# Pacing of the Pool engine's row gathers in both edge passes: waits added before each block of indirect DMAs

A Trainium2 kernel in raw Bass, reviewed for correctness before it was run.

## The reference

~~~python
import numpy as np
import jax
import jax.numpy as jnp
def _softmax(x, axis=-1):
    return jax.nn.softmax(x, axis=axis)
def _gelu(x):
    return jax.nn.gelu(x, approximate=True)
def _silu(x):
    return jax.nn.silu(x)
def _sigmoid(x):
    return jax.nn.sigmoid(x)
def _layernorm(x, axis=-1, eps=1e-05):
    m = jnp.mean(x, axis=axis, keepdims=True)
    v = jnp.var(x, axis=axis, keepdims=True)
    return (x - m) / jnp.sqrt(v + eps)
def _scatter_add(tgt, idx, src, axis=0):
    return tgt.at[idx].add(src)
def _segment_sum(src, seg, n):
    return jax.ops.segment_sum(src, seg, n)
kernel_name = 'mk_gnn_preln_d2_gnn_r8_fb43bb'
def setup_inputs(seed: int=0):
    np.random.seed(seed)
    _w = jnp.asarray
    def _rec_inputs():
        import jax
        import jax.numpy as jnp
        _gk = jax.random.key(seed)
        x = -0.000202 + 1 * jax.random.normal(jax.random.fold_in(_gk, 1), (6250, 128), jnp.float32)
        _s = jax.random.randint(jax.random.fold_in(_gk, 2), (50000,), 0, 6250, jnp.int32)
        _d = jax.random.randint(jax.random.fold_in(_gk, 3), (50000,), 0, 6250, jnp.int32)
        _loop = jnp.arange(6250, dtype=jnp.int32)
        src = jnp.concatenate([_s, _d, _loop])
        dst = jnp.concatenate([_d, _s, _loop])
        _o = jnp.argsort(dst, stable=True)
        src = src[_o]
        dst = dst[_o]
        edge_weight = jax.random.uniform(jax.random.fold_in(_gk, 12), (106250,), jnp.float32, 0.0, 0.999998)
        edge_weight1 = jax.random.uniform(jax.random.fold_in(_gk, 13), (106250, 1), jnp.float32, 0.0, 0.999998)
        return (x, src, dst, edge_weight, edge_weight1)
    x, src, dst, edge_weight, edge_weight1 = _rec_inputs()
    def _L0_gnn_setup():
        import jax, jax.numpy as jnp
        import numpy as np
        N_NODES = 6250
        N_EDGES = 80000
        D = 128
        BN_EPS = 1e-05
        NEG_SLOPE = 0.2
        def _gatv2(x, edge_index, edge_attr, Wl, bl, Wr, br, We, att, bias_out):
            src, dst = (edge_index[0], edge_index[1])
            xl = x @ Wl + bl
            xr = x @ Wr + br
            e = edge_attr @ We
            m = xl[src] + xr[dst] + e
            m = jax.nn.leaky_relu(m, NEG_SLOPE)
            logits = m @ att
            n = x.shape[0]
            mx = jax.ops.segment_max(logits, dst, num_segments=n)
            ex = jnp.exp(logits - mx[dst])
            den = jax.ops.segment_sum(ex, dst, num_segments=n)
            alpha = ex / (den[dst] + 1e-16)
            out = jax.ops.segment_sum(xl[src] * alpha[:, None], dst, num_segments=n)
            return out + bias_out
        key = jax.random.key(seed)
        ks = jax.random.split(key, 8)
        s = 1.0 / np.sqrt(D)
        x = jax.random.normal(ks[0], (N_NODES, D), dtype=jnp.float32)
        edge_index = jax.random.randint(ks[1], (2, N_EDGES), 0, N_NODES, dtype=jnp.int32)
        edge_attr = jax.random.uniform(ks[2], (N_EDGES, 1), dtype=jnp.float32)
        Wl = jax.random.normal(ks[3], (D, D), dtype=jnp.float32) * s
        Wr = jax.random.normal(ks[4], (D, D), dtype=jnp.float32) * s
        We = jax.random.normal(ks[5], (1, D), dtype=jnp.float32) * s
        att = jax.random.normal(ks[6], (D,), dtype=jnp.float32) * s
        return {'x': x, 'edge_index': edge_index, 'edge_attr': edge_attr, 'Wl': Wl, 'bl': jnp.zeros((D,), jnp.float32), 'Wr': Wr, 'br': jnp.zeros((D,), jnp.float32), 'We': We, 'att': att, 'bias_out': jnp.zeros((D,), jnp.float32), 'bn_gamma': jnp.ones((D,), jnp.float32), 'bn_beta': jnp.zeros((D,), jnp.float32)}
    _L0_gnn_all = _L0_gnn_setup()
    _L0_gnn_in = {k: v for k, v in _L0_gnn_all.items() if k in ('Wl', 'bl', 'Wr', 'br', 'We', 'att', 'bias_out', 'bn_gamma', 'bn_beta')}
    del _L0_gnn_all
    def _L1_gnn_setup():
        import jax, jax.numpy as jnp
        import numpy as np
        N, E, H = (6250, 100000, 128)
        LN_EPS = 1e-05
        def layer_norm(x, gamma, beta):
            mu = jnp.mean(x, axis=-1, keepdims=True)
            var = jnp.mean((x - mu) ** 2, axis=-1, keepdims=True)
            return (x - mu) * jax.lax.rsqrt(var + LN_EPS) * gamma + beta
        key = jax.random.key(seed)
        ks = jax.random.split(key, 8)
        sc = 1.0 / np.sqrt(2 * H)
        return {'x': jax.random.normal(ks[0], (N, H), dtype=jnp.float32), 'edge_index': jax.random.randint(ks[1], (2, E), 0, N, dtype=jnp.int64), 'edge_weights': jax.random.uniform(ks[2], (E,), dtype=jnp.float32), 'msg_w': jax.random.normal(ks[3], (2 * H, H), dtype=jnp.float32) * sc, 'msg_b': jnp.zeros((H,), jnp.float32), 'msg_g': jnp.ones((H,), jnp.float32), 'msg_beta': jnp.zeros((H,), jnp.float32), 'upd_w': jax.random.normal(ks[4], (2 * H, H), dtype=jnp.float32) * sc, 'upd_b': jnp.zeros((H,), jnp.float32), 'upd_g': jnp.ones((H,), jnp.float32), 'upd_beta': jnp.zeros((H,), jnp.float32), 'gate_w': jax.random.normal(ks[5], (H, 1), dtype=jnp.float32) / np.sqrt(H), 'gate_b': jnp.zeros((1,), jnp.float32)}
    _L1_gnn_all = _L1_gnn_setup()
    _L1_gnn_in = {k: v for k, v in _L1_gnn_all.items() if k in ('msg_w', 'msg_b', 'msg_g', 'msg_beta', 'upd_w', 'upd_b', 'upd_g', 'upd_beta', 'gate_w', 'gate_b')}
    del _L1_gnn_all
    return {'x': x, 'src': src, 'dst': dst, 'edge_weight': edge_weight, 'edge_weight1': edge_weight1, 'L0_gnn_Wl': _L0_gnn_in['Wl'], 'L0_gnn_bl': _L0_gnn_in['bl'], 'L0_gnn_Wr': _L0_gnn_in['Wr'], 'L0_gnn_br': _L0_gnn_in['br'], 'L0_gnn_We': _L0_gnn_in['We'], 'L0_gnn_att': _L0_gnn_in['att'], 'L0_gnn_bias_out': _L0_gnn_in['bias_out'], 'L0_gnn_bn_gamma': _L0_gnn_in['bn_gamma'], 'L0_gnn_bn_beta': _L0_gnn_in['bn_beta'], 'L1_gnn_msg_w': _L1_gnn_in['msg_w'], 'L1_gnn_msg_b': _L1_gnn_in['msg_b'], 'L1_gnn_msg_g': _L1_gnn_in['msg_g'], 'L1_gnn_msg_beta': _L1_gnn_in['msg_beta'], 'L1_gnn_upd_w': _L1_gnn_in['upd_w'], 'L1_gnn_upd_b': _L1_gnn_in['upd_b'], 'L1_gnn_upd_g': _L1_gnn_in['upd_g'], 'L1_gnn_upd_beta': _L1_gnn_in['upd_beta'], 'L1_gnn_gate_w': _L1_gnn_in['gate_w'], 'L1_gnn_gate_b': _L1_gnn_in['gate_b']}
def reference(x, src, dst, edge_weight, edge_weight1, L0_gnn_Wl, L0_gnn_bl, L0_gnn_Wr, L0_gnn_br, L0_gnn_We, L0_gnn_att, L0_gnn_bias_out, L0_gnn_bn_gamma, L0_gnn_bn_beta, L1_gnn_msg_w, L1_gnn_msg_b, L1_gnn_msg_g, L1_gnn_msg_beta, L1_gnn_upd_w, L1_gnn_upd_b, L1_gnn_upd_g, L1_gnn_upd_beta, L1_gnn_gate_w, L1_gnn_gate_b):
    import jax
    import jax.numpy as jnp
    def _L0_gnn_ref(x, edge_index, edge_attr, Wl, bl, Wr, br, We, att, bias_out, bn_gamma, bn_beta):
        import jax, jax.numpy as jnp
        import numpy as np
        N_NODES = 6250
        N_EDGES = 80000
        D = 128
        BN_EPS = 1e-05
        NEG_SLOPE = 0.2
        def _gatv2(x, edge_index, edge_attr, Wl, bl, Wr, br, We, att, bias_out):
            src, dst = (edge_index[0], edge_index[1])
            xl = x @ Wl + bl
            xr = x @ Wr + br
            e = edge_attr @ We
            m = xl[src] + xr[dst] + e
            m = jax.nn.leaky_relu(m, NEG_SLOPE)
            logits = m @ att
            n = x.shape[0]
            mx = jax.ops.segment_max(logits, dst, num_segments=n)
            ex = jnp.exp(logits - mx[dst])
            den = jax.ops.segment_sum(ex, dst, num_segments=n)
            alpha = ex / (den[dst] + 1e-16)
            out = jax.ops.segment_sum(xl[src] * alpha[:, None], dst, num_segments=n)
            return out + bias_out
        h = x + _gatv2(x, edge_index, edge_attr, Wl, bl, Wr, br, We, att, bias_out)
        h = jax.nn.gelu(h, approximate=False)
        mean = jnp.mean(h, axis=0)
        var = jnp.mean((h - mean) ** 2, axis=0)
        h = (h - mean) * jax.lax.rsqrt(var + BN_EPS) * bn_gamma + bn_beta
        return h
    def _L1_gnn_ref(x, edge_index, edge_weights, msg_w, msg_b, msg_g, msg_beta, upd_w, upd_b, upd_g, upd_beta, gate_w, gate_b):
        import jax, jax.numpy as jnp
        import numpy as np
        N, E, H = (6250, 100000, 128)
        LN_EPS = 1e-05
        def layer_norm(x, gamma, beta):
            mu = jnp.mean(x, axis=-1, keepdims=True)
            var = jnp.mean((x - mu) ** 2, axis=-1, keepdims=True)
            return (x - mu) * jax.lax.rsqrt(var + LN_EPS) * gamma + beta
        num_nodes = x.shape[0]
        src, dst = (edge_index[0], edge_index[1])
        em = jnp.concatenate([x[src], x[dst]], axis=-1)
        em = jax.nn.relu(layer_norm(em @ msg_w + msg_b, msg_g, msg_beta))
        em = em * edge_weights[:, None]
        msgs = jax.ops.segment_sum(em, dst, num_segments=num_nodes)
        counts = jax.ops.segment_sum(jnp.ones((src.shape[0], 1), x.dtype), dst, num_segments=num_nodes)
        valid = (counts > 0).astype(x.dtype)
        messages = msgs / (counts + 1e-08) * valid
        gate = jax.nn.sigmoid(x @ gate_w + gate_b)
        combined = jnp.concatenate([x, messages], axis=-1)
        h_new = jax.nn.relu(layer_norm(combined @ upd_w + upd_b, upd_g, upd_beta))
        return gate * h_new + (1.0 - gate) * x
    edge_index = jnp.stack([src, dst])
    h = jnp.maximum(_layernorm(x, axis=-1), 0.0)
    x = x + _L0_gnn_ref(h, edge_index, edge_weight1, L0_gnn_Wl, L0_gnn_bl, L0_gnn_Wr, L0_gnn_br, L0_gnn_We, L0_gnn_att, L0_gnn_bias_out, L0_gnn_bn_gamma, L0_gnn_bn_beta)
    h = jnp.maximum(_layernorm(x, axis=-1), 0.0)
    x = x + _L1_gnn_ref(h, edge_index, edge_weight, L1_gnn_msg_w, L1_gnn_msg_b, L1_gnn_msg_g, L1_gnn_msg_beta, L1_gnn_upd_w, L1_gnn_upd_b, L1_gnn_upd_g, L1_gnn_upd_beta, L1_gnn_gate_w, L1_gnn_gate_b)
    return x
_drawn_inputs = setup_inputs
def setup_inputs(seed=0):
    import zlib
    import numpy as np
    out = dict(_drawn_inputs(seed))
    spreads = {'L0_gnn_bl': (0.0, 0.466),
     'L0_gnn_br': (0.0, 2.0),
     'L0_gnn_bias_out': (0.0, 0.565),
     'L0_gnn_bn_gamma': (1.0, 0.2),
     'L0_gnn_bn_beta': (0.0, 0.1),
     'L1_gnn_msg_b': (0.0, 0.8),
     'L1_gnn_msg_g': (1.0, 0.6),
     'L1_gnn_msg_beta': (0.0, 0.8),
     'L1_gnn_upd_b': (0.0, 0.974),
     'L1_gnn_upd_g': (1.0, 0.2),
     'L1_gnn_upd_beta': (0.0, 0.467)}
    factors = {'edge_weight': 27.129, 'edge_weight1': 8.0, 'L0_gnn_Wr': 2.987, 'L0_gnn_We': 8.0}
    for name, (base, spread) in spreads.items():
        noise = np.random.default_rng([zlib.crc32(name.encode()), seed]).standard_normal(out[name].shape)
        drawn = base * np.exp(spread * noise) if base else spread * noise
        out[name] = jnp.asarray(drawn.astype(out[name].dtype))
    for name, factor in factors.items():
        out[name] = (out[name] * factor).astype(out[name].dtype)
    return out
~~~

## The kernel before

This version passed the check below.

Parts that the change does not touch are left out, as marked.

~~~python
from contextlib import ExitStack
import concourse.bass as bass
from concourse import mybir
F32 = mybir.dt.float32
I32 = mybir.dt.int32
I16 = mybir.dt.int16
BF16 = mybir.dt.bfloat16
ALU = mybir.AluOpType
ACT = mybir.ActivationFunctionType
AX_X = mybir.AxisListType.X
P = 128
N = 6250
D = 128
E = 106250
PP = 125
NT = 50
GT = 4
GROUPS = [(t, min(t + GT, NT)) for t in range(0, NT, GT)]
NG = len(GROUPS)
SLOT_GROUPS = [len(range(u, NG, 3)) for u in range(3)]
QT = 10
NQ = NT // QT
PIECES = [(0, 4), (4, 16), (16, 28), (28, 40), (40, NT)]
T = 13
CH = T * P
NCH = -(-E // CH)
FULL_CH = E // CH
REST_E = E - FULL_CH * CH
BLK = [(0, 4), (4, 7), (7, 10), (10, 13)]
NB = len(BLK)
BT = max(t1 - t0 for t0, t1 in BLK)
BC = BT * P
NGX = NG + NB
W = 125
NROW = N + 150
WINDOWS = -(-N // W) + 1
U = 4
BLOCKS = -(-(NCH * WINDOWS + 2 * U) // P) + 1
LIST = BLOCKS * P
SW = D + 3
C_DEN, C_NMAX, C_CNT = D, D + 1, D + 2
BIG = 1e30
SLOPE = 0.2
EPS = 1e-5
def gnn_layers(nc, a, out):
    with ExitStack() as ctx:
        def sb(name, shape, dt=F32):
            return ctx.enter_context(nc.sbuf_tensor(name, shape, dt))
        def sem(name):
            return ctx.enter_context(nc.semaphore(name))
        def dram(name, shape, dt=F32):
            return nc.dram_tensor(name, shape, dt).ap()
# ... lines 53 to 62 left out
        psum = ctx.enter_context(nc.psum_tensor("psum", [P, 8 * 512], F32))
        banks = [psum[:, n * 512:(n + 1) * 512] for n in range(8)]
        ROOM = 21000
# ... lines 66 to 136 left out
        def take(cols):
# ... lines 138 to 140 left out
            return room[:, lo:at[0]]
        xg = take(U * CH).rearrange("p (u e) -> p u e", u=U)
        dstb = take(CH).bitcast(I16).rearrange("p (u e) -> p u e", u=2)
        oht = take(CH).bitcast(BF16).rearrange("p (u e) -> p u e", u=2)
# ... lines 145 to 188 left out
        NZ = 6
# ... lines 190 to 236 left out
        class Pairs:
# ... lines 238 to 241 left out
            kept = [sem(f"kept_{u}") for u in range(2)]
            xg = [[sem(f"xg_{u}_{b}") for b in range(NB)] for u in range(U)]
            def __init__(self, n):
                self.n = n
# ... lines 246 to 321 left out
        NODE_ROWS = [(0, 112), (112, PP)]
        CHUNK_ROWS = [(0, 48), (48, FULL_CH)]
        STORE_ROWS = [(0, NCH), (NCH, NCH + 1)]
        def node_cols(table, p0, p1, t0, t1):
            return table[0:N, :].rearrange("(p t) f -> p t f", t=NT)[p0:p1, t0:t1, :]
        def turns(s, k, u, ring, n, last):
            here = (k - u) * (n // ring) + n
            return here + (last + U) * (n // ring) if s.n else here
        def nth(k, b):
            return k * NB + b
# ... lines 332 to 357 left out
        def load_field(eng, f):
            to = raw if f < 2 else raw.bitcast(F32)
            v = fields[f]
            for c0, c1 in CHUNK_ROWS:
# ... lines 362 to 384 left out
        NWA, NWB = len(first_weights), len(other_weights)
        @block.sync
        def _(sp):
            sp.dma_start(rec[:, 0, 0:T].bitcast(I32), a["src"][0:CH].rearrange("(p t) -> p t", t=T)).then_inc(gat.rec[0], 16)
            for q in range(NQ):
                for p0, p1 in NODE_ROWS:
                    sp.dma_start(node_x[p0:p1, q * QT:(q + 1) * QT, :],
                                 node_cols(a["x"], p0, p1, q * QT, (q + 1) * QT)).then_inc(s_x[q], 16)
            sp.wait_ge(s_padded, 1)
            for f in (0, 2, 3):
                load_field(sp, f)
            def store_rows(n, g):
                t0, t1 = GROUPS[g]
                sp.wait_ge(s_row, n * NGX + g + 1)
                for p0, p1 in NODE_ROWS:
                    sp.dma_start(node_cols(src_table[n], p0, p1, t0, t1),
                                 rows[p0:p1, g % 3, 0, 0:t1 - t0, :]).then_inc(s_src_out[g % 3], 16)
                for p0, p1 in NODE_ROWS:
                    sp.dma_start(node_cols(dst_table[n], p0, p1, t0, t1),
                                 rows[p0:p1, g % 3, 1, 0:t1 - t0, :]).then_inc(s_dst_out[g % 3], 16)
            def pair_of(k):
                settle(sp)
# ... lines 407 to 413 left out
            def load_window(n, s, v, b):
                sp.dma_start(dwin[0:W, v, :], dst_table[n][bass.ds(b, W), :]).then_inc(s.win[v], 16)
            def load_pair(n, s, k, v):
                c, b = pair_of(k)
                load_dst(s, k, v, c)
                load_window(n, s, v, b)
                return c
            def load_ew(c, v):
                sp.dma_start(oht[W:P, v, :], ew_perm[bass.ds(c, 1), :, :].rearrange("a s e -> (a s) e")).then_inc(gat.ew[v], 16)
            def state_rows(n, b):
                return state0[bass.ds(b, W), :] if n == 0 else state1[bass.ds(b, W), :]
            def width(n):
                return SW if n == 0 else D
            def feed(n, s):
                back = 2 - n
                def slot(k, u, end):
                    v = u % 2
                    w = (u - back) % 2
                    if n == 0 and type(k) is int and k == 2:
                        sp.wait_ge(s_zero0, NQ * 16)
                    if there(k, back, end):
                        b = value(sp, pair_list[bass.ds(k - back, 1), 1:2], N)
                        if there(k, back + 1, end):
                            sp.wait_ge(s.kept[1 - w], turns(s, k - back - 1, 1 - w, 2, 16, last))
                            settle(sp)
                        sp.dma_start(st_in[0:W, w, 0:width(n)], state_rows(n, b)).then_inc(s.st[w], 16)
                        if n == 1:
                            sp.dma_start(fac_in[0:W, w:w + 1], factor_rows[bass.ds(b, W), :]).then_inc(s_fac[w], 16)
                    if there(k, -3, end):
                        ge(sp, s.m, nth(k - 1, NB))
                        settle(sp)
                        if n == 1:
                            ge(sp, s.pm, 2 * k)
                            settle(sp)
                        load_rec(sp, s, k + 3, (u + 3) % U)
                    if there(k, -2, end):
                        sp.wait_ge(s.oh, k + 1)
                        settle(sp)
                        sp.wait_ge(s.split, k + 1)
                        settle(sp)
                        if n == 0:
                            sp.wait_ge(s.mask, nth(k + 1, 0))
                        else:
                            sp.wait_ge(s.rel, k + 1)
                        settle(sp)
                        c = load_pair(n, s, k + 2, v)
                        if n == 0:
                            sp.wait_ge(s.m, nth(k + 1, 0))
                            settle(sp)
                            load_ew(c, v)
                    if there(k, back, end):
                        sp.wait_ge(s.state, k - back + 1)
                        settle(sp)
                        sp.dma_start(state_rows(n, b), st_out[0:W, w, 0:width(n)]).then_inc(s.kept[w], 16)
                all_pairs(sp, slot, last, back)
            def first_destinations(n, s):
                firsts = []
                for k in range(2):
                    c, b = pair_of(k)
                    firsts.append((c, b))
                    load_dst(s, k, k, c)
                return firsts
            def first_windows(n, s, firsts):
                for u in range(3):
                    sp.wait_ge(s_dst_out[u], 32 * (n + 1) * SLOT_GROUPS[u])
                for k, (c, b) in enumerate(firsts):
                    load_window(n, s, k, b)
            for g in range(NG):
                store_rows(0, g)
                if g == 8:
                    sp.wait_ge(s_blk3, 1)
                    sp.dma_start(pair_list[0:P, :], lout).then_inc(s_list, 16)
            sp.wait_ge(s_counts, 1)
            blocks = block_count(sp)
            last = pair_count(sp)
            sp.wait_ge(s_list, 16)
            sp.wait_ge(s_dpout, 32)
            firsts = []
            for k in range(2):
                c, b = pair_of(k)
                load_dst(gat, k, k, c)
                if k == 0:
                    for u in range(3):
                        sp.wait_ge(s_dst_out[u], 32 * SLOT_GROUPS[u])
                    sp.wait_ge(s_pad, 32)
                load_window(0, gat, k, b)
                firsts.append(c)
            sp.wait_ge(s_we, 1)
            for v in range(2):
                sp.dma_start(dws[W:P, v, :, :], we_part[0:P - W, :, :]).then_inc(s_weout, 16)
            sp.wait_ge(s_ewp, 4)
            for c0, c1 in STORE_ROWS:
                sp.dma_start(ew_perm[c0:c1, :, :], ewp[c0:c1, :, :]).then_inc(s_ews, 16)
            sp.wait_ge(s_ews, 32)
            for k, c in enumerate(firsts):
                load_ew(c, k)
            with sp.Fori(1, blocks, 1) as kb:
                sp.wait_ge(s_blk3, kb + 1)
                sp.dma_start(pair_list[bass.ds(kb * P, P), :], lout).then_inc(s_list, 16)
            for q in range(NQ):
                sp.dma_start(state0[:, :].rearrange("(p t) f -> p t f", p=P)[:, q * QT:(q + 1) * QT, :],
                             zrow[:, :, :]).then_inc(s_zero0, 16)
            sp.wait_ge(s_list, blocks * 16)
            sp.wait_ge(s_list, 32)
            feed(0, gat)
            for u in range(2):
                sp.wait_ge(gat.kept[u], (last + U) * 8)
                settle(sp)
            for q, (t0, t1) in enumerate(PIECES):
                for p0, p1 in NODE_ROWS:
                    sp.dma_start(st_all[p0:p1, t0:t1, :], node_cols(state0, p0, p1, t0, t1)).then_inc(s_x[q], 16)
            for k in range(3):
                load_rec(sp, msg, k, k)
            firsts = first_destinations(1, msg)
            sp.wait_ge(s_factor, 1)
            sp.dma_start(factor_rows[0:N, :].rearrange("(p t) a -> p (t a)", t=NT), factor[:, :]).then_inc(s_fac_out, 16)
            sp.dma_start(factor_rows[N:NROW, :].rearrange("(a f) b -> a (f b)", a=1), zrow[0:1, 0:2, 0:75]).then_inc(s_fac_out, 16)
            for g, (t0, t1) in enumerate(GROUPS):
                sp.wait_ge(s_x1, g + 1)
                for p0, p1 in NODE_ROWS:
                    sp.dma_start(node_cols(x1_rows, p0, p1, t0, t1), node_x[p0:p1, t0:t1, :]).then_inc(s_x1_out, 16)
            for g in range(NG):
                store_rows(1, g)
            first_windows(1, msg, firsts)
            sp.wait_ge(s_zero1, NQ * 16)
            sp.wait_ge(s_fac_out, 32)
            feed(1, msg)
            for u in range(2):
                sp.wait_ge(msg.kept[u], (last + U) * 16)
                settle(sp)
            for q, (t0, t1) in enumerate(PIECES):
                for p0, p1 in NODE_ROWS:
                    sp.dma_start(msum[p0:p1, t0:t1, :], node_cols(state1, p0, p1, t0, t1)).then_inc(s_x[q], 16)
            for g, (t0, t1) in enumerate(GROUPS):
                sp.wait_ge(s_fin, g + 1)
                for p0, p1 in NODE_ROWS:
                    sp.dma_start(node_cols(out, p0, p1, t0, t1), node_x[p0:p1, t0:t1, :]).then_inc(s_out, 16)
            sp.wait_ge(s_out, NG * 32)
        @block.gpsimd
        def _(pool):
            pool.memset(ident[:, :], 0.0).then_inc(s_init, 1)
            pool.wait_ge(s_init, 1)
            pool.affine_select(out=ident[:, :], in_=ident[:, :], compare_op=ALU.not_equal, fill=1.0,
                               base=0, pattern=[[-1, P]], channel_multiplier=1).then_inc(s_ident, 1)
            pool.iota(iota_w[:, :], pattern=[[1, W]], base=0, channel_multiplier=0,
                      allow_small_or_imprecise_dtypes=True).then_inc(s_iota, 1)
            pool.iota(iota_c[:, :], pattern=[[1, NCH]], base=0, channel_multiplier=0,
                      allow_small_or_imprecise_dtypes=True).then_inc(s_iota, 1)
            pool.iota(iota_p[:, :], pattern=[[0, 1]], base=0, channel_multiplier=1,
                      allow_small_or_imprecise_dtypes=True).then_inc(s_iota, 1)
            pool.iota(k_col[:, :], pattern=[[0, 1]], base=0, channel_multiplier=1,
                      allow_small_or_imprecise_dtypes=True).then_inc(s_iota, 1)
            pool.wait_ge(s_iota, 4)
            pool.memset(raw[NCH:NCH + 1, 0, :], 0).then_inc(s_padrow, 1)
            pool.wait_ge(s_padrow, 1)
            pool.memset(raw[NCH:NCH + 1, 1, :], -1).then_inc(s_padrow, 1)
            pool.wait_ge(s_padrow, 2)
            pool.memset(raw[NCH:NCH + 1, 2:4, :], 0).then_inc(s_padrow, 1)
            pool.wait_ge(s_padrow, 3)
            n = NCH + 1
            pool.wait_ge(s_edges[1], 48)
            pool.tensor_copy(dst_f[0:n, :], raw[0:n, 1, :]).then_inc(s_dstf, 1)
            for c0, c1 in STORE_ROWS:
                pool.wait_ge(s_dstf, 1)
                settle(pool)
                pool.dma_start(rec_rows[c0:c1, 1, :], dst_f[c0:c1, :]).then_inc(s_rec, 16)
            def gather_pair(n, s, k, u):
                pool.wait_ge(s.rec[u], turns(s, k, u, U, 16, last))
                table = (a["x"], x1_rows)[n] if type(k) is int and k == 0 else src_table[n]
                for b, (t0, t1) in enumerate(BLK):
                    if type(k) is not int or k >= U:
                        if n == 0:
                            pool.wait_ge(s.sum, nth(k - U, b + 1))
                        else:
                            pool.wait_ge(s.m, nth(k - U, b + 1))
                    settle(pool)
                    for t in range(t0, t1):
                        pool.indirect_dma_start(
                            out=xg[:, u, t * P:(t + 1) * P], out_offset=None, in_=table[:, :],
                            in_offset=bass.IndirectOffsetOnAxis(ap=rec[:, u, t:t + 1].bitcast(I32), axis=0),
                        ).then_inc(s.xg[u][b], 16)
            last = 0
            gather_pair(0, gat, 0, 0)
            pool.wait_ge(s_edges[0], 48)
            settle(pool)
            for c0, c1 in STORE_ROWS:
                pool.dma_start(rec_rows[c0:c1, 0, :].bitcast(I32), raw[c0:c1, 0, :]).then_inc(s_rec, 16)
            pool.wait_ge(s_edges[2], 48)
            settle(pool)
            for c0, c1 in STORE_ROWS:
                pool.dma_start(rec_rows[c0:c1, 2, :].bitcast(I32), raw[c0:c1, 2, :]).then_inc(s_rec, 16)
            for to, v in other_weights:
                pool.dma_start(to, v).then_inc(s_wb, 16)
            pool.wait_ge(s_dperm, 1)
            settle(pool)
            for c0, c1 in STORE_ROWS:
                pool.dma_start(dst_perm[c0:c1, :], dperm[c0:c1, :]).then_inc(s_dpout, 16)
            pool.wait_ge(s_zrow, 2)
            settle(pool)
            for n in range(2):
                pool.dma_start(dst_table[n][N:NROW, :], zrow[0:75, 0:2, 0:D]).then_inc(s_pad, 16)
            def tables_stored(n):
                for u in range(3):
                    pool.wait_ge(s_src_out[u], 32 * (n + 1) * SLOT_GROUPS[u])
            pool.wait_ge(s_counts, 1)
            last = pair_count(pool)
            tables_stored(0)
            def first_slot(k, u, end):
                if type(k) is not int or k > 0:
                    gather_pair(0, gat, k, u)
            all_pairs(pool, first_slot, last, 0)
            pool.wait_ge(s_x[NQ - 1], 64)
            settle(pool)
            for q in range(NQ):
                pool.dma_start(state1[:, :].rearrange("(p t) f -> p t f", p=P)[:, q * QT:(q + 1) * QT, :],
                               zrow[:, :, 0:D]).then_inc(s_zero1, 16)
            pool.wait_ge(s_x1_out, NG * 32)
            def second_slot(k, u, end):
                if type(k) is int and k == 1:
                    tables_stored(1)
                gather_pair(1, msg, k, u)
            all_pairs(pool, second_slot, last, 0)
        def piece_of(t1):
            return next(q for q, piece in enumerate(PIECES) if t1 <= piece[1])
        def turn_rows(pe, n, g):
            t0, t1 = GROUPS[g]
            pe.wait_ge(s_norm, n * NGX + g + 1)
            ge(pe, s_ht, n * NGX + g - 1 if g > 1 else 0)
            for t in range(t0, t1):
                i = nc.tensor.transpose(turn_ps[g % 2][:, t - t0, 0:PP], node_h[:, t, :], ident[0:PP, 0:PP])
            i.then_inc(s_tr, 1)
        def project(pe, n, g, weights):
            t0, t1 = GROUPS[g]
            pe.wait_ge(s_ht, n * NGX + g + 1)
            ge(pe, s_row, n * NGX + g - 1 if g > 1 else 0)
            for t in range(t0, t1):
                i = nc.tensor.matmul(rows_ps[g % 2][0:PP, t - t0, :], feat_h[:, t, :], weights[:, :], start=True, stop=True)
            i.then_inc(s_proj, 1)
        def spread_chunks(pe):
            pe.wait_ge(s_cstat, 1)
            for q in range(2):
                i = nc.tensor.matmul(banks[7][:, q * P:q * P + NCH], cstat[0:NCH, q:q + 1].to_broadcast([NCH, P]),
                                     ident[0:NCH, 0:NCH], start=True, stop=True)
            i.then_inc(s_crow, 1)
        def tables(pe, n, weights):
            turn_rows(pe, n, 0)
            for g in range(NG):
                if g + 1 < NG:
                    turn_rows(pe, n, g + 1)
                project(pe, n, g, weights)
                if n == 0 and g == 6:
                    spread_chunks(pe)
        RAW_NORM, RAW_TURN, RAW_FEATURES, RAW_PROJECT, RAW_ROWS = (range(i, i + 2 * NB, 2) for i in (1, 3, 4, 5, 6))
        raw_bank = [banks[i] for i in (0, 1, 6, 7)]
        def raw_group(n, b):
            return n * NGX + NG + b
        def raw_turn(pe, n, b):
            t0, t1 = BLK[b]
            pe.wait_ge(s_norm, raw_group(n, b) + 1)
            for t in range(t0, t1):
                j = t - t0
                i = nc.tensor.transpose(raw_bank[b][:, j * P:(j + 1) * P], xg[:, 0, t * P:(t + 1) * P], ident[:, :])
            i.then_inc(s_tr, 1)
        def raw_project(pe, n, b, weights):
            t0, t1 = BLK[b]
            pe.wait_ge(s_ht, raw_group(n, b) + 1)
            for j in range(t1 - t0):
                i = nc.tensor.matmul(raw_bank[b][:, j * P:(j + 1) * P], raw_f[:, b % 2, j * P:(j + 1) * P], weights[:, 0:D],
                                     start=True, stop=True)
            i.then_inc(s_proj, 1)
        @block.tensor
        def _(pe):
            pe.wait_ge(s_ident, 1)
            pe.wait_ge(s_wa, NWA * 16)
            tables(pe, 0, w_lr)
            pe.wait_ge(s_counts, 1)
            last = pair_count(pe)
            m_bank, logit_bank, turn_bank = banks[0:2], banks[2:4], banks[4:6]
            sum_bank = [banks[6], banks[7]]
            def gat_message(k, u, b):
                s, v, c = gat, u % 2, b % 2
                t0, t1 = BLK[b]
                cols = slice(0, (t1 - t0) * P)
                if b == 0:
                    pe.wait_ge(s.oh, k + 1)
                    pe.wait_ge(s.split, k + 1)
                    pe.wait_ge(s.ew[v], turns(s, k, v, 2, 16, last))
                ge(pe, s.act, nth(k, b) - 1)
                for p in range(3):
                    nc.tensor.matmul(m_bank[c][:, cols], dws[:, v, p, :], oht[:, v, t0 * P:t1 * P], start=(p == 0), stop=False,
                                     skip_group_check=True)
                if type(k) is int and k == 0:
                    pe.wait_ge(s_row, raw_group(0, b) + 1)
                pe.wait_ge(s.xg[u][b], turns(s, k, u, U, 16 * (t1 - t0), last))
                for t in range(t0, t1):
                    j = t - t0
                    i = nc.tensor.matmul(m_bank[c][:, j * P:(j + 1) * P], xg[:, u, t * P:(t + 1) * P], ident[:, :],
                                         start=False, stop=(t == t1 - 1), is_transpose=True, skip_group_check=True)
                i.then_inc(s.m, 1)
            def gat_logits(k, u, b):
                s, c = gat, b % 2
                t0, t1 = BLK[b]
                cols = slice(0, (t1 - t0) * P)
                pe.wait_ge(s.act, nth(k, b) + 1)
                ge(pe, s.negl, nth(k, b) - 1)
                nc.tensor.matmul(logit_bank[c][0:W, cols], natt[:, :], act_m[:, c, cols], start=True, stop=True).then_inc(s.logit, 1)
            def gat_prob_t(k, u, b):
                s, c = gat, b % 2
                t0, t1 = BLK[b]
                pe.wait_ge(s.pt, nth(k, b) + 1)
                ge(pe, s.prob, nth(k, b) - 1)
                for j in range(t1 - t0):
                    i = nc.tensor.transpose(turn_bank[c][:, j * P:j * P + W], prob_wt[0:W, c, j * P:(j + 1) * P], ident[0:W, 0:W])
                i.then_inc(s.ptt, 1)
            def gat_sums(k, u, b):
                s, c = gat, b % 2
                t0, t1 = BLK[b]
                pe.wait_ge(s.prob, nth(k, b) + 1)
                if b == 0:
                    ge(pe, s.state, k - 1)
                for t in range(t0, t1):
                    i = nc.tensor.matmul(sum_bank[u % 2][0:W, 0:D], prob[:, c, t - t0, 0:W], xg[:, u, t * P:(t + 1) * P],
                                         start=(t == 0), stop=(t == T - 1), skip_group_check=True)
                i.then_inc(s.sum, 1)
            def lagged(stage, k, u, b, lag, end):
                back = -((b - lag) // NB)
                if there(k, back, end):
                    stage(k - back, (u - back) % U, (b - lag) % NB)
            def gat_slot(k, u, end):
                for b in range(NB):
                    if there(k, 0, end):
                        gat_message(k, u, b)
                    lagged(gat_logits, k, u, b, 1, end)
                    lagged(gat_prob_t, k, u, b, 5, end)
                    lagged(gat_sums, k, u, b, 6, end)
            pe.wait_ge(s_row, NG)
            raw_turn(pe, 0, 0)
            for b in range(NB):
                if b + 1 < NB:
                    raw_turn(pe, 0, b + 1)
                raw_project(pe, 0, b, w_lr)
            pe.wait_ge(s_natt, 1)
            pe.wait_ge(s_weout, 32)
            all_pairs(pe, gat_slot, last, 2)
            def turn_att(g):
                t0, t1 = GROUPS[g]
                pe.wait_ge(s_att, piece_of(t1) + 1)
                ge(pe, s_gelu, g - 1)
                nc.tensor.matmul(turn_ps[g % 2][:, 0:t1 - t0, 0:PP], ident[:, :], feat_h[:, t0:t1, :], start=True, stop=False,
                                 skip_group_check=True)
                for t in range(t0, t1):
# ... lines 765 to 784 left out
            def msg_message(k, u, b):
                s, v = msg, u % 2
                t0, t1 = BLK[b]
                cols = slice(0, (t1 - t0) * P)
                if b == 0:
# ... lines 790 to 793 left out
                if type(k) is int and k == 0:
                    pe.wait_ge(s_row, raw_group(1, b) + 1)
                pe.wait_ge(s.xg[u][b], turns(s, k, u, U, 16 * (t1 - t0), last))
                nc.tensor.matmul(msg_bank[b][:, cols], ident[:, :], xg[:, u, t0 * P:t1 * P], start=True, stop=False,
                                 skip_group_check=True)
                for t in range(t0, t1):
# ... lines 800 to 804 left out
            def msg_sums(k, u, b):
                s = msg
                t0, t1 = BLK[b]
                pe.wait_ge(s.zr, nth(k, b) + 1)
                if b == 0:
# ... lines 810 to 866 left out
        HALVES = [(0, 2 * QT), (2 * QT, NT)]
        OUT_PARTS = [(0, 3), (3, 6), (6, 9), (9, NG)]
        PARTS = [[(0, QT), (QT, 2 * QT), (2 * QT, NT)], HALVES, [(GROUPS[g0][0], GROUPS[g1 - 1][1]) for g0, g1 in OUT_PARTS]]
# ... lines 870 to 875 left out
        RELU_ACT = 11
        def t_end(g):
            return GROUPS[g][1]
        FIRST = next(g for g in range(NG) if GROUPS[g][1] == HALVES[0][1]) + 1
        @block.scalar
        def _(act):
# ... lines 882 to 900 left out
            def weights_part(h):
                if h == 0:
                    act.wait_ge(s_padrow, 3)
                    act.wait_ge(s_edges[3], 48)
                    v = raw[0:NCH + 1, 3, :].bitcast(F32).rearrange("c (p t) -> c t p", t=T)
                else:
                    act.wait_ge(s_ewp, 2)
                    v = ewl[0:NCH + 1, :].rearrange("c (t p) -> c t p", t=T)
# ... lines 909 to 913 left out
            def tables_of(n):
                deviations(n, 0)
                ahead = FIRST if n == 1 else 2
                for g in range(ahead):
                    norm_rows(n, g)
# ... lines 919 to 929 left out
            def raw_norm(n, b):
                act.wait_ge(s_norm_scale, raw_part(n) + 1)
                for t in range(*BLK[b]):
                    rows_t = xg[:, 0, t * P:(t + 1) * P]
                    i = nc.scalar.activation(rows_t, rows_t, ACT.Identity, bias=raw_nmr[:, t:t + 1], scale=raw_rstd[:, t:t + 1])
                i.then_inc(s_norm, 1)
            def raw_features(n, b):
                t0, t1 = BLK[b]
                cols = slice(0, (t1 - t0) * P)
                act.wait_ge(s_tr, raw_group(n, b) + 1)
# ... lines 940 to 962 left out
            def split_high(s, k, u):
                v = u % 2
                act.wait_ge(s.win[v], turns(s, k, v, 2, 16, last))
                ge(act, s.m, nth(k - 2, NB))
                nc.scalar.activation(dws[0:W, v, 0, :], dwin[0:W, v, :], ACT.Copy).then_inc(s.hi, 1)
# ... lines 968 to 970 left out
            def gat_low(k, u, b):
                s = gat
                t0, t1 = BLK[b]
                cols = slice(0, (t1 - t0) * P)
                act.wait_ge(s.m, nth(k, b) + 1)
                ge(act, s.act, nth(k, b))
                nc.scalar.activation(m_low[:, cols], m_bank[b % 2][:, cols], ACT.Copy, scale=SLOPE).then_inc(s.low, 1)
            def gat_exp(k, u, b):
                s = gat
                t0, t1 = BLK[b]
                act.wait_ge(s.nloc, k + 1)
                ge(act, s.ptt, nth(k, b) - 1)
# ... lines 983 to 986 left out
            def gat_prob(k, u, b):
                s, c = gat, b % 2
                t0, t1 = BLK[b]
                n = t1 - t0
                act.wait_ge(s.ptt, nth(k, b) + 1)
# ... lines 992 to 1029 left out
            def msg_squares(k, u, b):
                s, c = msg, b % 2
                t0, t1 = BLK[b]
                act.wait_ge(s.hg, nth(k, b) + 1)
                ge(act, s.z, nth(k, b) - 1)
# ... lines 1035 to 1040 left out
            def msg_relu(k, u, b):
                s = msg
                t0, t1 = BLK[b]
                cols = slice(0, (t1 - t0) * P)
                act.wait_ge(s.z, nth(k, b) + 1)
# ... lines 1046 to 1071 left out
            def msg_features(g):
                t0, t1 = GROUPS[g]
                act.wait_ge(s_mtr, g + 1)
                ge(act, s_u, NG + g - 1 if g > 1 else 0)
                nc.scalar.activation(mt[:, g % 2, 0:t1 - t0, 0:PP], turn_ps[g % 2][:, 0:t1 - t0, 0:PP], ACT.Copy).then_inc(s_mt, 1)
            def norm_out(g):
# ... lines 1078 to 1089 left out
            DEV_AT = (1, 0, 1)
# ... lines 1091 to 1105 left out
        def _(dve):
# ... lines 1107 to 1142 left out
            def raw_scale(n, s):
                for b, (t0, t1) in enumerate(BLK):
                    dve.wait_ge(s.xg[0][b], turns(s, 0, 0, U, 16 * (t1 - t0), last))
                    for t in range(t0, t1):
                        dve.bn_stats(raw_stats[:, t, :], xg[:, 0, t * P:(t + 1) * P]).then_inc(s_stats, 1)
                dve.wait_ge(s_stats, STAT0[n] + NT + T)
                me, mo, ve, vo = (raw_stats[:, :, i] for i in (1, 4, 2, 5))
# ... lines 1150 to 1160 left out
            def raw_rows(n, b, bias):
                t0, t1 = BLK[b]
                nt = t1 - t0
                dve.wait_ge(s_proj, raw_group(n, b) + 1)
                dve.tensor_tensor(xg[:, 0, t0 * P:t1 * P].rearrange("p (j f) -> p j f", f=D),
                                  raw_bank[b][:, 0:nt * P].rearrange("p (j f) -> p j f", f=D),
                                  bias[:, 0:D].unsqueeze(1).to_broadcast([P, nt, D]), ALU.add).then_inc(s_row, 1)
# ... lines 1168 to 1231 left out
            def rest_of_weights(h):
# ... lines 1233 to 1237 left out
                if h == 0:
                    dve.tensor_tensor(left, ew, ewp[0:NCH + 1, 0, :].rearrange("c (t p) -> c t p", t=T), ALU.subtract).then_inc(s_ewp, 1)
                else:
                    dve.tensor_tensor(ewp[0:NCH + 1, 2, :], ewl[0:NCH + 1, :], ewp[0:NCH + 1, 1, :], ALU.subtract).then_inc(s_ewp, 1)
            def edge_row_parts():
# ... lines 1243 to 1302 left out
            def one_hot(s, k, u):
                v = u % 2
                dve.wait_ge(s.dst[v], turns(s, k, v, 2, 32, last))
                dve.tensor_tensor(node_id[:, v:v + 1], iota_p[:, :], pair_info[:, v, 2:3].bitcast(F32), ALU.add).then_inc(s.id, 1)
                dve.wait_ge(s.id, k + 1)
                ge(dve, s.m, nth(k - 2, NB))
                if s is gat:
                    dve.tensor_scalar(oht[0:W, v, :], dstb[0:W, v, :], node_id[0:W, v:v + 1], None, ALU.is_equal, ALU.add,
                                      accum_out=cloc[0:W, u:u + 1]).then_inc(s.oh, 1)
                else:
                    dve.tensor_scalar(oht[0:W, v, :], dstb[0:W, v, :], node_id[0:W, v:v + 1], None, ALU.is_equal).then_inc(s.oh, 1)
            def mask(k, u, b):
                s, v = gat, u % 2
                cols = slice(BLK[b][0] * P, BLK[b][1] * P)
                dve.wait_ge(s.id, k + 1)
                dve.tensor_scalar(nmask[0:W, v, cols], dstb[0:W, v, cols], node_id[0:W, v:v + 1], BIG, ALU.not_equal,
# ... lines 1319 to 1328 left out
            def gat_leaky(k, u, b):
                s, c = gat, b % 2
                t0, t1 = BLK[b]
                cols = slice(0, (t1 - t0) * P)
                dve.wait_ge(s.low, nth(k, b) + 1)
                ge(dve, s.logit, nth(k, b) - 1)
                dve.tensor_tensor(act_m[:, c, cols], m_bank[c][:, cols], m_low[:, cols], ALU.max).then_inc(s.act, 1)
            def gat_max(k, u, b):
                s, v = gat, u % 2
                t0, t1 = BLK[b]
                dve.wait_ge(s.logit, nth(k, b) + 1)
                dve.wait_ge(s.mask, nth(k, b + 1))
# ... lines 1341 to 1349 left out
            def gat_merge(k, u):
                s, v = gat, u % 2
                dve.wait_ge(s.st[v], turns(s, k, v, 2, 16, last))
                dve.wait_ge(s.nloc, k + 1)
                ge(dve, s.esh, k)
# ... lines 1355 to 1475 left out
            def msg_relative(k, u):
                s, v = msg, u % 2
                dve.wait_ge(s.rec[u], turns(s, k, u, U, 16, last))
                dve.wait_ge(s.dst[v], turns(s, k, v, 2, 32, last))
                dve.tensor_scalar(rel[:, v, :], rec[:, u, T:2 * T], pair_info[:, v, 2:3].bitcast(F32), None,
                                  ALU.subtract).then_inc(s.rel, 1)
            PM = [(0, BLK[1][1]), (BLK[1][1], T)]
# ... lines 1483 to 1490 left out
            def msg_scale(k, u, b):
                s, c = msg, b % 2
                t0, t1 = BLK[b]
                nt = t1 - t0
                dve.wait_ge(s.m, nth(k, b) + 1)
# ... lines 1496 to 1499 left out
            def msg_norm(k, u, b):
                s, c = msg, b % 2
                t0, t1 = BLK[b]
                nt = t1 - t0
                dve.wait_ge(s.std, nth(k, b) + 1)
# ... lines 1505 to 1512 left out
            def msg_add(k, u):
                s, v = msg, u % 2
                dve.wait_ge(s.st[v], turns(s, k, v, 2, 16, last))
                dve.wait_ge(s.sum, nth(k, NB))
                dve.wait_ge(s_fac[v], (k - v) * 8 + 16)
# ... lines 1518 to 1559 left out
            def add_rows(g):
                t0, t1 = GROUPS[g]
                rows_g = msum[0:PP, t0:t1, :]
                if g < RELU_ACT:
                    dve.wait_ge(s_ur, g + 1)
                    dve.tensor_tensor(node_x[:, t0:t1, :], node_x[:, t0:t1, :], rows_g, ALU.add).then_inc(s_fin, 1)
                else:
                    dve.wait_ge(s_ub, g + 1)
                    for t in range(t0, t1):
# ... lines 1569 to 1581 left out
_INS = ["x", "src", "dst", "edge_weight", "edge_weight1", "L0_gnn_Wl", "L0_gnn_bl", "L0_gnn_Wr", "L0_gnn_br",
# ... lines 1583 to 1585 left out
def kernel(**inputs):
# ... lines 1587 to 1592 left out
    for name in _INS:
        v = _np.ascontiguousarray(inputs[name])
        arrays[f"in_{name}"] = v
        args[name] = nc.dram_tensor(f"in_{name}", v.shape, _mybir.dt.from_np(v.dtype), kind="ExternalInput").ap()
    out = nc.dram_tensor("out_rows", (N, D), _mybir.dt.float32, kind="ExternalOutput").ap()
# ... lines 1598 to 1601 left out
~~~

## The change

The gathers that fill `xg` run up to `U` = 4 pairs ahead of the tensor engine, so many indirect DMAs can be queued at once. The change bounds that queue. From pair `U` on, before a block's gathers are issued, Pool waits until all but one of the preceding block's gathers have been counted. For block 0 the preceding block is the last block of the previous pair. One gather is left outstanding so that the DMA engines do not run dry between blocks.

~~~diff
--- before.py
+++ after.py
@@ -585,8 +585,15 @@
                         if n == 0:
                             pool.wait_ge(s.sum, nth(k - U, b + 1))
                         else:
                             pool.wait_ge(s.m, nth(k - U, b + 1))
+                        if b > 0:
+                            p0, p1 = BLK[b - 1]
+                            pool.wait_ge(s.xg[u][b - 1], turns(s, k, u, U, 16 * (p1 - p0), last) - 16)
+                        else:
+                            p0, p1 = BLK[NB - 1]
+                            w = (u - 1) % U
+                            pool.wait_ge(s.xg[w][NB - 1], turns(s, k - 1, w, U, 16 * (p1 - p0), last) - 16)
                     settle(pool)
                     for t in range(t0, t1):
                         pool.indirect_dma_start(
                             out=xg[:, u, t * P:(t + 1) * P], out_offset=None, in_=table[:, :],
~~~

## The check

The check is the build for the chip, then a run in the instruction-level simulator with its race detector on. The run must end, and the outputs must be finite and agree with the reference within bounds. The ways it can end:

A. it passes
B. a data race: two accesses to the same memory (SBUF, PSUM or DRAM) that nothing orders, a PSUM bank conflict among them
C. a semaphore race: a wait that different increments can meet, or an increment or clear that is not ordered with a wait and can change what the wait sees
D. deadlock or hang: instructions wait on each other for ever, whether the build finds the cycle, the simulator stops, or the run times out
E. NaN or inf turns up in an output or on the way
F. wrong values: finite, but they differ from the reference by more than the check allows
G. a read of memory that was never written or still holds another tile's data, or an access out of bounds
H. the build refuses the kernel: no space, an operand or instruction that the hardware rules do not allow, or a check of the builder such as low-precision accumulation
I. the chip stops the program with an error

## The review, before the run

**What changed.** Only `gather_pair` changes, and only the branch for `k >= U` or a symbolic `k`. No address, shape, dtype or arithmetic moves, so layout, uninitialised reads and numerics stay as in the passing version.

**Reuse of `xg` (safe).** The consumer waits are still there: `pool.wait_ge(s.sum, nth(k - U, b + 1))` in pass 0 and `pool.wait_ge(s.m, nth(k - U, b + 1))` in pass 1. The readers' waits on the full `turns(s, k, u, U, 16 * (t1 - t0), last)` are untouched. Extra waits cannot remove a data ordering.

**Count arithmetic (reachable).** `BLK` has 4, 3, 3 and 3 tiles, so one use adds 64, 48, 48 and 48.
- For a 64-count block, `turns` gives `(k - u) * 16 + 64`. At k=4, u=0 that is 128, and the new wait before b=1 asks `xg[0][0]` for 112.
- For b=0 at k=4, w=3 and k-1=3. `turns` gives 48, and the wait asks `xg[3][3]` for 32.
- With symbolic k, `k - 1 - w` stays a multiple of 4, so `12 * (k - 1 - w)` is right.
- In pass 1 the `(last + U) * (n // ring)` base is added as it is for the readers.

**Deadlock (none).** Each new wait looks at gathers Pool has already issued, and those need nothing further from Pool to land. The first four pairs skip the branch. The `gather_pair(0, gat, 0, 0)` call made with `last = 0` skips it too.

**Build.** `turns(...) - 16` is the same kind of affine expression as the existing waits, and the waits stand before `settle(pool)`. There is some extra register work on Pool, a small risk.

**Who increments what the new waits read.** This is the place that deserves least trust. All gathers of a block share one semaphore: `.then_inc(s.xg[u][b], 16)` inside `for t in range(t0, t1)`, with nothing between them.

At k=4, b=0, Pool has issued the three gathers of pair 3, block 3, and each adds 16 to `xg[3][3]`. The wait is for 32 of 48. Any two of the three can meet it. On the chip, so can partial counts of all three, because each DMA's 16 arrives engine by engine.

At b=1 the wait is 112. The old round left 64, four gathers are in flight, and any three suffice. Blocks 2 and 3 ask for two of three. The same holds on every later trip and in pass 1.

Nothing earlier orders those gathers. The preceding `s.sum` or `s.m` wait concerns pair k-4, while these DMAs belong to pair k or k-1. Sharing the Pool queue does not order them either: the Trainium skill's "DMA: Bandwidth & Descriptors" says completions are not FIFO per issuing engine. It also says that DMAs in flight on one semaphore can fill each other's counts.

The rest of the kernel avoids this pattern. `s.xg[u][b]` is split by slot and block, `s_src_out[g % 3]` by ring slot, and `s.win[v]` and `s.kept[w]` by parity. The visible DMA waits ask for the whole amount outstanding: `s_ews` 32, `s_edges` 48, `s_x1_out` `NG * 32`. If queue order were accepted as completion order, one semaphore per stream would do. The new waits are the only visible ones that stop 16 short with several DMAs pending.

No data depends on which gather remains, so values would still be right. The semaphore condition itself is still ambiguous, and a race detector that tracks which increments release a wait should report it. The first report should come at pair 4. Passing requires the detector either to treat DMAs of one queue as ordered or to ignore ambiguous waits that guard no data.

**Chances.** A 0.17, B 0.03, C 0.74, D 0.02, E 0.00, F 0.01, G 0.01, H 0.02, I 0.00.

Forecast: C.

## The result

The version failed with a semaphore race.

~~~text
SemaphoreRace: Pool (I-2303) waits for semaphore $182 xg_3_3 >= 32, which can be met by Pool (I-2274) (incremented it to 16), Pool (I-2277) (incremented it to 32) and also by Pool (I-2277) (incremented it to 32), Pool (I-2280) (incremented it to 48): on hardware the wait may pass after either.
~~~

## The repair

A later version passed the same check. Against the failing version:

~~~diff
--- before.py
+++ after.py
@@ -580,27 +580,24 @@
             def gather_pair(n, s, k, u):
                 pool.wait_ge(s.rec[u], turns(s, k, u, U, 16, last))
                 table = (a["x"], x1_rows)[n] if type(k) is int and k == 0 else src_table[n]
                 for b, (t0, t1) in enumerate(BLK):
                     if type(k) is not int or k >= U:
                         if n == 0:
                             pool.wait_ge(s.sum, nth(k - U, b + 1))
                         else:
                             pool.wait_ge(s.m, nth(k - U, b + 1))
-                        if b > 0:
-                            p0, p1 = BLK[b - 1]
-                            pool.wait_ge(s.xg[u][b - 1], turns(s, k, u, U, 16 * (p1 - p0), last) - 16)
-                        else:
-                            p0, p1 = BLK[NB - 1]
-                            w = (u - 1) % U
-                            pool.wait_ge(s.xg[w][NB - 1], turns(s, k - 1, w, U, 16 * (p1 - p0), last) - 16)
                     settle(pool)
                     for t in range(t0, t1):
+                        if t == t0 + 2 and (type(k) is not int or k >= U):
+                            w, e = (u, b - 1) if b else ((u - 1) % U, NB - 1)
+                            pool.wait_ge(s.xg[w][e], turns(s, k if b else k - 1, w, U, 16 * (BLK[e][1] - BLK[e][0]), last))
+                            settle(pool)
                         pool.indirect_dma_start(
                             out=xg[:, u, t * P:(t + 1) * P], out_offset=None, in_=table[:, :],
                             in_offset=bass.IndirectOffsetOnAxis(ap=rec[:, u, t:t + 1].bitcast(I32), axis=0),
                         ).then_inc(s.xg[u][b], 16)
             last = 0
             gather_pair(0, gat, 0, 0)
             pool.wait_ge(s_edges[0], 48)
             settle(pool)
             for c0, c1 in STORE_ROWS:
~~~

## Why

**The fault.** All gathers of one block add to one semaphore, `.then_inc(s.xg[u][b], 16)`, inside `for t in range(t0, t1)`. Nothing orders their completions against each other. The added waits ask for one gather less than the total, `turns(s, k - 1, w, U, 16 * (p1 - p0), last) - 16`, while all of those gathers may still be in flight.

**How the message arises.** `xg_3_3` is slot 3, block 3, which covers tiles 10, 11 and 12 from `BLK` entry `(10, 13)`. Slot 3 is first filled by pair 3. The increments to 16, 32 and 48 are therefore pair 3's three gathers: I-2274, I-2277 and I-2280.

Of the added Pool waits, only the `b == 0` branch reaches block 3. In pass 0 its value is `(k - 1 - w) * 12 + 48 - 16`. With w = 3 this equals 32 only when k - 1 = 3, so I-2303 is the wait before block 0 of pair 4. That is the first added wait the program reaches.

The semaphore started from 0 and three adds of 16 could all be pending, so any two reach 32. The tool prints two such sets: I-2274 with I-2277, and I-2277 with I-2280. After the wait, Pool cannot know which gather is still out.

The preceding `s.sum` wait does not help, because it concerns pair k - U. Issue from one Pool queue does not help either, since the checker does not take it as completion order.

The other added waits have the same form. At pair 4, block 1, the wait is 112, with 64 from the earlier round and four gathers pending, so any three meet it. Only this one report is shown, so it does not cover those waits or pass 1.

**The repair.** Two lines matter.
- The wait now asks for the full count: `turns(s, k if b else k - 1, w, U, 16 * (BLK[e][1] - BLK[e][0]), last)`, with no `- 16`. For pair 4, block 0 this is 48, and for block 1 it is 128. Only all pending gathers together reach it. No later increment can stand in, because that semaphore is next used four pairs on.
- `if t == t0 + 2` moves the wait behind the first two gathers of the current block. Those gathers add to a different semaphore, so DMAs can stay in flight while Pool waits, and the drained semaphore is not touched. Every block has at least three tiles, so the condition holds once in each block.

The first line removes the fault. The second keeps the overlap that the `- 16` was meant to give. This is a cure and not a silencing: the wait now names one definite state, in which every gather of the preceding block has landed.

The choice of `w` and `e` is the old choice written shorter. The `s.sum` and `s.m` waits, the gather operands and the `k >= U` condition are unchanged and have no part in the fault. The second `settle(pool)` matches the one that `gather_pair` already has between its waits and its DMAs; its body is not shown.

**Not settled.** Dropping only the `- 16` at the old place should also give an unambiguous wait; not run. No timing is shown, so the cost or gain of either pacing is unknown.

## On a chip

Wrong values on a chip are not to be expected: the readers of `xg` still wait for full counts, overwriting is still guarded by `s.sum` and `s.m`, and the earlier version passed without these waits. The pacing would be looser than it looks, because the Trainium skill's "DMA: Bandwidth & Descriptors" says increments arrive engine by engine and an intermediate value does not tell which bytes have landed, so 32 of 48 may be partial counts of all three gathers. This rests on the code and that page; no chip run is shown.

## The review in hindsight

The review was right in letter, place and number. The deciding step was to list the pending increments against the threshold: "The wait is for 32 of 48. Any two of the three can meet it." That matches `xg_3_3 >= 32` in the message, and pair 4 was named as the first report.

It then closed the two ways out: that the `s.sum` or `s.m` wait already orders those gathers, and that a shared queue orders them. It also did not let the harmlessness of the data decide the letter: "No data depends on which gather remains, so values would still be right. The semaphore condition itself is still ambiguous". Comparing with the kernel's other visible DMA waits, which ask for the whole amount outstanding, showed the new form to be the exception. No real flaw shows.

## What to carry to other kernels

When a change adds a wait on a semaphore that several DMAs in flight share, list the pending increments and ask whether more than one subset reaches the threshold. A wait for the count of all but one of several unordered DMAs that share a semaphore is a semaphore race even if no data depends on it. To leave some DMAs in flight, wait for the full count of an older batch after issuing, on another semaphore, part of a next batch that does not depend on the older one, as the repair does. Issue on one queue does not stand in for completion order.
